# A change to a kernel

A Trainium2 kernel in Tile for eight cores. Each change is traced through the code before it is run; then its result is given, and at the end why.

## The inputs

From the reference program:

~~~python
kernel_name = 'mk_adj_ffn_d1_adj_r2_b35186'
~~~

The reference program's inputs, by name, type and shape, before any split over the cores:

~~~text
x: bfloat16 [10000, 128]
adj: bfloat16 [10000, 10000]
L0_gnn_item_feat: bfloat16 [10000, 128]
L0_gnn_W_item: bfloat16 [128, 128]
L0_gnn_b_item: bfloat16 [128]
L0_gnn_W_user: bfloat16 [128, 128]
L0_gnn_b_user: bfloat16 [128]
L0_ffn_Wg: bfloat16 [128, 8]
L0_ffn_bg: bfloat16 [8]
L0_ffn_bias: bfloat16 [8]
L0_ffn_W1: bfloat16 [8, 128, 256]
L0_ffn_b1: bfloat16 [8, 256]
L0_ffn_W2: bfloat16 [8, 256, 128]
L0_ffn_b2: bfloat16 [8, 128]
~~~

## The kernel

This version passes the check below.

~~~python
from contextlib import ExitStack
import concourse.tile as tile
from concourse import bass, mybir
from concourse.expressions import smax
from concourse.libnrt import CoreAddress, get_dma_mask_from_physical, logical_to_physical_core_id
BF = mybir.dt.bfloat16
F32 = mybir.dt.float32
U32 = mybir.dt.uint32
ACTF = mybir.ActivationFunctionType
ALU = mybir.AluOpType
POOL = mybir.EngineType.Pool
R = 1264
PRE = 112
QW = 2496
Q3 = 8720
N = 10000
EPS = 1e-5
GROUPS = [[0, 1], [2, 3], [4, 5], [6, 7], [8, 9]]
UNITS = [(0, 10), (10, 10), (20, 10), (30, 10)]
def input_shard_spec():
    return {}
def kernel(tc, ins, outs):
    import numpy as np
    nc = tc.nc
    adj, x, F = ins["adj"], ins["x"], ins["L0_gnn_item_feat"]
    out = outs[0]
    pid = nc.sync.partition_id()
    rowN = nc.sync.snap(pid * R, min_val=0, max_val=7 * R)
    rowP = nc.sync.snap(smax(pid * R - PRE, 0), min_val=0, max_val=7 * R - PRE)
    with ExitStack() as es:
        cpool = es.enter_context(tc.sbuf_pool(name="const", bufs=1))
        apool = es.enter_context(tc.sbuf_pool(name="adjp", bufs=6))
        tpool = es.enter_context(tc.sbuf_pool(name="tp", bufs=6))
        wpool = es.enter_context(tc.sbuf_pool(name="work", bufs=2))
        ps_g = es.enter_context(tc.psum_pool(name="psg", bufs=2))
        ps_h = es.enter_context(tc.psum_pool(name="psh", bufs=2))
        ps_y = es.enter_context(tc.psum_pool(name="psy", bufs=2))
        ps_m = es.enter_context(tc.psum_pool(name="psm", bufs=2))
        es.enter_context(tc.manual_schedule())
        def C(shape, dt, name):
            return cpool.tile(shape, dt, name=name)
        id_d = nc.inline_tensor(np.eye(128, dtype=mybir.dt.np(BF)), name="ident_d")
        io_d = nc.inline_tensor(np.tile(np.arange(8, dtype=np.float32), (128, 1)), name="iota_d")
        ident = C([128, 128], BF, "ident")
        iota = C([128, 8], F32, "iota")
        xt = C([128, 10, 128], BF, "xt")
        w2 = C([128, 2, 128], BF, "w2")
        ft = C([128, 40, 260], BF, "ft")
        bi = C([128, 128], BF, "bi")
        bu = C([1, 128], BF, "bu")
        ones = C([1, 128], BF, "ones")
        zer = C([128, 130], BF, "zer")
        brow = C([8, 256], BF, "brow")
        b2 = C([8, 128], BF, "b2")
        wg = C([128, 8], BF, "wg")
        gb2 = C([128, 2, 8], BF, "gb2")
        gb = C([128, 8], F32, "gb")
        W1 = C([128, 8, 256], BF, "W1")
        W2 = C([128, 8, 256], BF, "W2")
        at9 = [C([128, 4, 1280], BF, f"at9{c}") for c in range(2)]
        mhalf = C([128, 10], F32, "mhalf")
        nc.gpsimd.memset(mhalf[:], -0.5)
        nc.vector.memset(ft[:, :, 0:2], 1.0)
        nc.vector.memset(ft[:, :, 258:260], 1.0)
        nc.vector.memset(ones[:], 1.0)
        nc.vector.memset(zer[:], 0.0)
        for c in range(2):
            nc.gpsimd.memset(at9[c][:, 3, :].bitcast(U32), 0)
        recv = [C([128, 7, len(g) * 128], BF, f"recv{i}") for i, g in enumerate(GROUPS)]
        def urows(t):
            if t < 8:
                return (rowN + (t // 2) * 256 + t % 2, 2, 128)
            return (rowN + 1024, 1, 128) if t == 8 else (rowP, 1, PRE)
        nc.scalar.dma_start(out=ident[:], in_=id_d[:, :])
        nc.scalar.dma_start(out=w2[:, 0, :], in_=ins["L0_gnn_W_item"][:, :])
        nc.scalar.dma_start(out=w2[:, 1, :], in_=ins["L0_gnn_W_user"][:, :])
        def load_f(q):
            b0, nb = UNITS[q]
            for a in range(4):
                n = 9 if (q == 3 and a < 3) else nb
                c0 = a * QW + b0 * 64 if (a < 3 or b0 < 20) else Q3 + (b0 - 20) * 64
                nc.sync.dma_start(out=ft[32 * a:32 * a + 32, b0:b0 + n, 2:258],
                                    in_=F[c0:c0 + n * 64, :].rearrange("(b i t) d -> i b (t d)", i=32, t=2))
            if b0 == 20:
                nc.gpsimd.memset(ft[96:120, 20, :], 0.0)
        chunks = {}
        def load_chunk(t, c):
            at = apool.tile([128, 4, 1280], BF, name="at") if t < 9 else at9[c]
            r0, step, cnt = urows(t)
            for a in range(4):
                n = 1216 if (c == 1 and a < 3) else 1280
                c0 = a * QW + c * 1280 if (a < 3 or c == 0) else Q3
                if t < 9:
                    src = adj[bass.ds(r0, 128, step=step) if step > 1 else bass.ds(r0, 128), c0:c0 + n]
                    nc.sync.dma_start(out=at[32 * a:32 * a + 32, :, 0:n], in_=src.rearrange("(n u) j -> u n j", u=32))
                else:
                    src = adj[bass.ds(r0, 96), c0:c0 + n]
                    nc.sync.dma_start(out=at[32 * a:32 * a + 32, 0:3, 0:n], in_=src.rearrange("(n u) j -> u n j", u=32))
                    nc.sync.dma_start(out=at[32 * a:32 * a + 16, 3, 0:n], in_=adj[bass.ds(r0 + 96, 16), c0:c0 + n])
            chunks[t, c] = at
        load_f(0)
        for k in range(4):
            nc.sync.dma_start(out=xt[:, 2 * k:2 * k + 2, :], in_=x[bass.ds(rowN + 256 * k, 256), :].rearrange("(p j) d -> p j d", j=2))
        load_chunk(0, 0)
        load_f(1)
        nc.sync.dma_start(out=xt[:, 8, :], in_=x[bass.ds(rowN + 1024, 128), :])
        nc.vector.memset(xt[96:128, 9, :], 0.0)
        nc.sync.dma_start(out=xt[0:PRE, 9, :], in_=x[bass.ds(rowP, PRE), :])
        load_chunk(0, 1)
        load_f(2)
        load_f(3)
        nc.gpsimd.dma_start(out=bi[:], in_=ins["L0_gnn_b_item"][None, :].broadcast_to([128, 128]))
        nc.gpsimd.dma_start(out=bu[:], in_=ins["L0_gnn_b_user"][None, :])
        nc.gpsimd.dma_start(out=wg[:], in_=ins["L0_ffn_Wg"][:, :])
        nc.gpsimd.dma_start(out=gb2[:, 0, :], in_=ins["L0_ffn_bg"][None, :].broadcast_to([128, 8]))
        nc.gpsimd.dma_start(out=gb2[:, 1, :], in_=ins["L0_ffn_bias"][None, :].broadcast_to([128, 8]))
        nc.gpsimd.dma_start(out=iota[:], in_=io_d[:, :])
        nc.gpsimd.dma_start(out=brow[:], in_=ins["L0_ffn_b1"][:, :])
        nc.gpsimd.dma_start(out=b2[:], in_=ins["L0_ffn_b2"][:, :])
        WT = C([128, 2, 128], BF, "WT")
        p = ps_m.tile([128, 2, 128], BF, name="m_ps")
        for i in range(2):
            nc.tensor.transpose(p[:, i, :], w2[:, i, :], ident[:])
        nc.scalar.copy(out=WT[:], in_=p[:])
        b1T = C([128, 2, 8], F32, "b1T")
        xnT = C([128, 10, 128], BF, "xnT")
        def norm_stats(src, js, tag):
            nt = len(js)
            st = wpool.tile([128, nt, 6], F32, name=f"st{tag}")
            mv = wpool.tile([128, nt, 2], F32, name=f"mv{tag}")
            for i, j in enumerate(js):
                nc.vector.bn_stats(out=st[:, i, :], in_=src(j))
            for i in range(nt):
                nc.vector.bn_aggr(out=mv[:, i, :], in_=st[:, i, :])
            rs = wpool.tile([128, nt, 2], F32, name=f"rs{tag}")
            nc.gpsimd.tensor_scalar(out=mv[:, :, 1:2], in0=mv[:, :, 1:2], scalar1=EPS, scalar2=None, op0=ALU.add)
            nc.gpsimd.tensor_tensor(out=rs[:, :, 0:1], in0=mv[:, :, 1:2], in1=mhalf[:, 0:nt].unsqueeze(2), op=ALU.pow)
            nc.vector.scalar_tensor_tensor(out=rs[:, :, 1:2], in0=mv[:, :, 0:1], scalar=-1.0, in1=rs[:, :, 0:1], op0=ALU.mult, op1=ALU.mult)
            return rs
        def normalise(src, js, rs, tag):
            xn = wpool.tile([128, len(js), 128], BF, name=f"xn{tag}")
            for i, j in enumerate(js):
                nc.scalar.activation(out=xn[:, i, :], in_=src(j), func=ACTF.Identity, bias=rs[:, i, 1:2], scale=rs[:, i, 0:1])
            return xn
        def transpose_tiles(xn, n, dst):
            p = ps_m.tile([128, n, 128], BF, name="m_ps")
            for q in range(n):
                nc.tensor.transpose(p[:, q, :], xn[:, q, :], ident[:])
            nc.scalar.copy(out=dst, in_=p[:])
        def ln1_stages():
            st = []
            for js in ([0, 1, 2, 3], [4, 5, 6, 7], [8, 9]):
                d = {}
                def a(js=js, d=d):
                    d["rs"] = norm_stats(lambda j: xt[:, j, :], js, "a")
                    d["xn"] = normalise(lambda j: xt[:, j, :], js, d["rs"], "a")
                def b(js=js, d=d):
                    transpose_tiles(d["xn"], len(js), xnT[:, js[0]:js[-1] + 1, :])
                st += [a, b]
            def c():
                p = ps_m.tile([128, 2, 8], BF, name="m_ps")
                for k in range(2):
                    nc.tensor.transpose(p[:, k, :], brow[:, k:256:2], ident[0:8, 0:8])
                nc.scalar.copy(out=b1T[:], in_=p[:])
                nc.vector.tensor_add(out=gb[:], in0=gb2[:, 0, :], in1=gb2[:, 1, :])
            return st + [c]
        cc = es.enter_context(tc.collective(replica_groups=[list(range(8))], shared_outs=[r[:] for r in recv], sems=5))
        Ts = {}
        def transposes(t, q):
            at = chunks[t, q // 2]
            T = tpool.tile([128, 10, 4, 64], BF, name="T")
            s = (q % 2) * 640
            nb = 9 if q == 3 else 10
            nc.vector.transpose(T[:, 0:nb].rearrange("p b n u -> p n b u").bitcast(U32),
                                at[:, :, s:s + nb * 64].rearrange("p n (b u) -> p n b u", u=64).bitcast(U32))
            if q == 3:
                nc.vector.transpose(T[96:128, 9].bitcast(U32), at[96:128, :, 1216:1280].bitcast(U32))
            Ts[t, q] = T
        Gs = {}
        def matmuls(t, q):
            T = Ts[t, q]
            if q == 0:
                Gs[t] = ps_g.tile([128, 130], F32, name="G")
                nc.tensor.matmul(Gs[t][:], lhsT=zer[:, 0:128], rhs=zer[:], start=True, stop=False)
            G = Gs[t]
            for b in range(10):
                p0 = 96 if (q == 3 and b == 9) else 0
                v = T[p0:128, b].rearrange("p n (u t) -> p (n u) t", t=2)
                last = q == 3 and b == 9
                nc.tensor.matmul(G[:, 0:129], lhsT=v[:, :, 0], rhs=ft[p0:128, 10 * q + b, 1:130], start=False, stop=False)
                nc.tensor.matmul(G[:, 1:130], lhsT=v[:, :, 1], rhs=ft[p0:128, 10 * q + b, 130:259], start=False, stop=last)
        gsum = {}
        def drain(t):
            gt = wpool.tile([128, 128], BF, name=f"gt{t % 2}")
            nc.scalar.copy(out=gt[:], in_=Gs[t][:, 1:129])
            s = wpool.tile([128, 1], F32, name=f"s{t % 2}")
            nc.vector.reduce_sum(out=s[:], in_=Gs[t][:, 0:130:129], axis=mybir.AxisListType.X)
            gsum[t] = (gt, s)
        sent = {}
        def store(g, home, tgt):
            total = sum(bin(get_dma_mask_from_physical(logical_to_physical_core_id(home[0] + q, home[1]), tgt)).count("1") for q in range(1, 8))
            cc.wait_inc(cc.sems[g], total, acquire=[recv[g][:]])
            if g < 4:
                store_rows(R + 256 * g, 7, 256, recv[g][:])
            else:
                v = recv[g][:].rearrange("p s (j d) -> p s j d", j=2)
                store_rows(R + 1024, 7, 128, v[:, :, 0, :])
                store_rows(R - PRE, 7, 128, v[0:PRE, :, 1, :])
        def store_rows(r0, n, w, src):
            base = out[r0:N, :]
            dst = bass.AP(base.tensor, base.offset, [[w, src.shape[0]], [R * 128, n], [1, w]])
            nc.gpsimd.dma_start(out=dst, in_=src)
        def exchange(g, o):
            sent[g] = o
            for arm in tc.SwitchCoreId([POOL], n=128):
                r = arm.logical % 8
                home = arm.logical - r
                tgt = logical_to_physical_core_id(home, arm.node_id_4)
                if r:
                    peer = CoreAddress.from_physical(tgt)
                    mask = get_dma_mask_from_physical(arm.pa.phys, tgt)
                    cc.remote_dma(recv[g][:, r - 1, :], o[:].rearrange("p j d -> p (j d)"), remote_sem=cc.sems[g],
                                  pid=peer.pnc, routing_id=peer.rid, dma_engine_mask=mask)
                else:
                    if g == 0:
                        cc.wait_entry_barrier(synchronizes=[recv[0][:]])
                    if g < 4:
                        nc.gpsimd.dma_start(out=out[256 * g:256 * g + 256, :].rearrange("(p j) d -> p j d", j=2), in_=o[:])
                    else:
                        nc.gpsimd.dma_start(out=out[1024:1152, :], in_=o[:, 0, :])
                    for q in ([g - 1] if 0 < g < 4 else [3, 4] if g == 4 else []):
                        store(q, (home, arm.node_id_4), tgt)
        def post_stages(g, final):
            js = GROUPS[g]
            nt = len(js)
            U = nt * 128
            d = {}
            W = wpool.tile
            def p1():
                p = ps_m.tile([128, nt, 128], BF, name="m_ps")
                for i, t in enumerate(js):
                    nc.tensor.transpose(p[:, i, :], gsum[t][0][:], ident[:])
                d["gT"] = W([128, nt, 128], BF, name="gT")
                nc.scalar.copy(out=d["gT"][:], in_=p[:])
            def p2():
                p = ps_m.tile([128, nt, 128], F32, name="m_ps")
                z = W([128, nt, 128], F32, name="z")
                d["x1"] = W([128, nt, 128], F32, name="x1")
                for i, t in enumerate(js):
                    nc.tensor.matmul(p[:, i, :], lhsT=xnT[:, t, :], rhs=WT[:, 1, :], start=True, stop=False)
                    nc.tensor.matmul(p[:, i, :], lhsT=ones[:], rhs=bu[:], start=False, stop=False)
                    nc.tensor.matmul(p[:, i, :], lhsT=d["gT"][:, i, :], rhs=WT[:, 0, :], start=False, stop=True)
                for i, t in enumerate(js):
                    nc.vector.scalar_tensor_tensor(out=z[:, i, :], in0=bi[:], scalar=gsum[t][1][:, 0:1], in1=p[:, i, :], op0=ALU.mult, op1=ALU.add)
                nc.vector.scalar_tensor_tensor(out=d["x1"][:], in0=z[:], scalar=0.0, in1=xt[:, js[0]:js[-1] + 1, :], op0=ALU.max, op1=ALU.add)
            def p3():
                src = lambda i: d["x1"][:, i, :]
                rs = norm_stats(src, list(range(nt)), "b")
                d["xn2"] = normalise(src, list(range(nt)), rs, "b")
            def p4():
                d["xT2"] = W([128, nt, 128], BF, name="xT2")
                transpose_tiles(d["xn2"], nt, d["xT2"][:])
            def p5():
                p = ps_m.tile([128, nt, 8], F32, name="m_ps")
                for i in range(nt):
                    nc.tensor.matmul(p[:, i, :], lhsT=d["xT2"][:, i, :], rhs=wg[:], start=True, stop=True)
                L = W([128, nt, 8], F32, name="L")
                nc.vector.tensor_tensor(out=L[:], in0=p[:], in1=gb[:].unsqueeze(1).broadcast_to([128, nt, 8]), op=ALU.add)
                M8 = d["M8"] = W([128, nt, 8], F32, name="M8")
                I8 = d["I8"] = W([128, nt, 8], U32, name="I8")
                for i in range(nt):
                    nc.vector.max(out=M8[:, i, :], in_=L[:, i, :])
                    nc.vector.max_index(out=I8[:, i, :], in_max=M8[:, i, :], in_values=L[:, i, :])
            def p6():
                M8, I8 = d["M8"], d["I8"]
                ev = nc.vector if final else nc.gpsimd
                ws = W([128, nt, 4], F32, name="ws")
                ev.tensor_sub(out=ws[:, :, 0:1], in0=M8[:, :, 1:2], in1=M8[:, :, 0:1])
                nc.scalar.activation(out=ws[:, :, 3:4], in_=ws[:, :, 0:1], func=ACTF.Sigmoid)
                nc.scalar.activation(out=ws[:, :, 2:3], in_=ws[:, :, 0:1], func=ACTF.Sigmoid, scale=-1.0)
                IF = W([128, nt, 2], F32, name="IF")
                nc.vector.tensor_copy(out=IF[:], in_=I8[:, :, 0:2])
                cb = W([128, 2, nt, 8], F32, name="cb")
                nc.vector.tensor_tensor(out=cb[:], in0=iota[:].unsqueeze(1).unsqueeze(1).broadcast_to([128, 2, nt, 8]),
                                        in1=IF[:].rearrange("p n q -> p q n").unsqueeze(3).broadcast_to([128, 2, nt, 8]), op=ALU.is_equal)
                ev.tensor_tensor(out=cb[:], in0=cb[:], in1=ws[:, :, 2:4].rearrange("p n q -> p q n").unsqueeze(3).broadcast_to([128, 2, nt, 8]), op=ALU.mult)
                c = d["c"] = W([128, nt, 8], F32, name="c")
                ev.tensor_add(out=c[:], in0=cb[:, 0], in1=cb[:, 1])
                d["cbf"] = W([128, nt, 8], BF, name="cbf")
                ev.tensor_copy(out=d["cbf"][:], in_=c[:])
            def p7():
                p = ps_m.tile([8, nt, 128], BF, name="m_ps")
                for i in range(nt):
                    nc.tensor.transpose(p[:, i, :], d["cbf"][:, i, :], ident[:])
                d["cT"] = W([8, nt, 128], BF, name="cT")
                nc.scalar.copy(out=d["cT"][:], in_=p[:])
            def p8():
                p = ps_m.tile([128, nt, 128], F32, name="m_ps")
                for i in range(nt):
                    nc.tensor.matmul(p[:, i, :], lhsT=d["cT"][:, i, :], rhs=b2[:], start=True, stop=True)
                nc.vector.tensor_tensor(out=d["x1"][:], in0=d["x1"][:], in1=p[:], op=ALU.add)
                if not final:
                    d["ys"] = W([128, 8, nt, 128], BF, name="ys")
                d["o"] = W([128, nt, 128], BF, name="o")
            def ex(e):
                def run():
                    if e < 8:
                        ph = ps_h.tile([128, 2, U], F32, name="ph")
                        h = W([128, 2, U], BF, name="h")
                        for k in range(2):
                            nc.tensor.matmul(ph[:, k, :], lhsT=W1[:, e, k:256:2], rhs=d["xT2"][:].rearrange("p j u -> p (j u)"), start=True, stop=True)
                        for k in range(2):
                            nc.scalar.activation(out=h[:, k, :], in_=ph[:, k, :], func=ACTF.Relu, bias=b1T[:, k, e:e + 1], scale=1.0)
                        d["h", e] = h
                    if e > 0:
                        f = e - 1
                        h = d["h", f]
                        py = ps_y.tile([128, nt, 128], F32, name="py")
                        for i in range(nt):
                            for k in range(2):
                                nc.tensor.matmul(py[:, i, :], lhsT=h[:, k, 128 * i:128 * i + 128], rhs=W2[:, f, 128 * k:128 * k + 128], start=(k == 0), stop=(k == 1))
                        for i in range(nt):
                            c = d["c"][:, i, f:f + 1]
                            if final:
                                nc.vector.scalar_tensor_tensor(out=(d["o"] if f == 7 else d["x1"])[:, i, :], in0=py[:, i, :], scalar=c,
                                                               in1=d["x1"][:, i, :], op0=ALU.mult, op1=ALU.add)
                            else:
                                nc.scalar.activation(out=d["ys"][:, f, i, :], in_=py[:, i, :], func=ACTF.Copy, scale=c)
                return run
            def fin():
                if not final:
                    ys = d["ys"]
                    for w in (4, 2, 1):
                        nc.gpsimd.tensor_add(out=ys[:, 0:w], in0=ys[:, 0:w], in1=ys[:, w:2 * w])
                    nc.gpsimd.tensor_add(out=d["o"][:], in0=d["x1"][:], in1=ys[:, 0])
            def send():
                exchange(g, d["o"])
            return [p1, p2, p3, p4, p5, p6, p7, p8] + [ex(e) for e in range(9)] + [fin, send]
        units = [(t, q) for g in GROUPS for t in g for q in range(4)]
        pending = ln1_stages()
        left = 4
        transposes(*units[0])
        transposes(*units[1])
        loads = [(t, c) for g in GROUPS for t in g for c in range(2)][2:]
        for u, (t, q) in enumerate(units):
            if u % 2 == 0 and loads:
                load_chunk(*loads.pop(0))
            if u == 4:
                nc.sync.dma_start(out=W1[:], in_=ins["L0_ffn_W1"][:, :, :].rearrange("e d h -> d e h"))
                nc.sync.dma_start(out=W2[:], in_=ins["L0_ffn_W2"][:, :, :].rearrange("e (p c) d -> p e (c d)", c=2))
            if u + 2 < len(units):
                transposes(*units[u + 2])
            matmuls(t, q)
            n = -(-len(pending) // left) if left > 0 else len(pending)
            for _ in range(n):
                pending.pop(0)()
            left -= 1
            if q == 3:
                drain(t)
                g = next(i for i, js in enumerate(GROUPS) if t in js)
                if t == GROUPS[g][-1]:
                    assert not pending
                    pending = post_stages(g, g == len(GROUPS) - 1)
                    left = 7
        for s in pending:
            s()
~~~

## The check

Each version is built for the chip and then run in the instruction-level simulator with its race detector on. The run must end, and the outputs must be finite and agree with the reference within bounds. A version can fail by a data race, a semaphore race, a deadlock, NaN or inf, wrong values, a read of memory that it has not written, or a refusal by the build. The simulator fills memory that was never written with NaN and refuses most reads of bytes that still belong to an earlier tile. Tile gives a tile its slot at its first write; tiles of one tag take their slots in the order in which the code first writes them, while other ready work may be reordered; a deadlock over slots is found when the kernel is built.

## Change 1, to the kernel above

~~~diff
--- before.py
+++ after.py
@@ -15,7 +15,7 @@
 Q3 = 8720
 N = 10000
 EPS = 1e-5
-GROUPS = [[0, 1], [2, 3], [4, 5], [6, 7], [8, 9]]
+GROUPS = [[0, 1], [2, 3], [4, 5], [6, 7], [8], [9]]
 UNITS = [(0, 10), (10, 10), (20, 10), (30, 10)]
 def input_shard_spec():
     return {}
@@ -27,11 +27,14 @@
     pid = nc.sync.partition_id()
     rowN = nc.sync.snap(pid * R, min_val=0, max_val=7 * R)
     rowP = nc.sync.snap(smax(pid * R - PRE, 0), min_val=0, max_val=7 * R - PRE)
+    pid_a = nc.scalar.partition_id()
+    rowA = nc.scalar.snap(pid_a * R, min_val=0, max_val=7 * R)
+    rowPA = nc.scalar.snap(smax(pid_a * R - PRE, 0), min_val=0, max_val=7 * R - PRE)
     with ExitStack() as es:
         cpool = es.enter_context(tc.sbuf_pool(name="const", bufs=1))
         apool = es.enter_context(tc.sbuf_pool(name="adjp", bufs=6))
         tpool = es.enter_context(tc.sbuf_pool(name="tp", bufs=6))
-        wpool = es.enter_context(tc.sbuf_pool(name="work", bufs=2))
+        wpool = es.enter_context(tc.sbuf_pool(name="work", bufs=3))
         ps_g = es.enter_context(tc.psum_pool(name="psg", bufs=2))
         ps_h = es.enter_context(tc.psum_pool(name="psh", bufs=2))
         ps_y = es.enter_context(tc.psum_pool(name="psy", bufs=2))
@@ -64,13 +67,11 @@
         nc.vector.memset(ft[:, :, 258:260], 1.0)
         nc.vector.memset(ones[:], 1.0)
         nc.vector.memset(zer[:], 0.0)
-        for c in range(2):
-            nc.gpsimd.memset(at9[c][:, 3, :].bitcast(U32), 0)
         recv = [C([128, 7, len(g) * 128], BF, f"recv{i}") for i, g in enumerate(GROUPS)]
         def urows(t):
             if t < 8:
                 return (rowN + (t // 2) * 256 + t % 2, 2, 128)
-            return (rowN + 1024, 1, 128) if t == 8 else (rowP, 1, PRE)
+            return (rowN + 1024, 1, 128) if t == 8 else (rowP, 1, 128)
         nc.scalar.dma_start(out=ident[:], in_=id_d[:, :])
         nc.scalar.dma_start(out=w2[:, 0, :], in_=ins["L0_gnn_W_item"][:, :])
         nc.scalar.dma_start(out=w2[:, 1, :], in_=ins["L0_gnn_W_user"][:, :])
@@ -84,31 +85,36 @@
             if b0 == 20:
                 nc.gpsimd.memset(ft[96:120, 20, :], 0.0)
         chunks = {}
-        def load_chunk(t, c):
-            at = apool.tile([128, 4, 1280], BF, name="at") if t < 9 else at9[c]
+        def load_part(t, c, o, w):
+            if (t, c) not in chunks:
+                chunks[t, c] = apool.tile([128, 4, 1280], BF, name="at") if t < 9 else at9[c]
+            at = chunks[t, c]
             r0, step, cnt = urows(t)
             for a in range(4):
-                n = 1216 if (c == 1 and a < 3) else 1280
-                c0 = a * QW + c * 1280 if (a < 3 or c == 0) else Q3
-                if t < 9:
-                    src = adj[bass.ds(r0, 128, step=step) if step > 1 else bass.ds(r0, 128), c0:c0 + n]
-                    nc.sync.dma_start(out=at[32 * a:32 * a + 32, :, 0:n], in_=src.rearrange("(n u) j -> u n j", u=32))
-                else:
-                    src = adj[bass.ds(r0, 96), c0:c0 + n]
-                    nc.sync.dma_start(out=at[32 * a:32 * a + 32, 0:3, 0:n], in_=src.rearrange("(n u) j -> u n j", u=32))
-                    nc.sync.dma_start(out=at[32 * a:32 * a + 16, 3, 0:n], in_=adj[bass.ds(r0 + 96, 16), c0:c0 + n])
-            chunks[t, c] = at
+                n = min(w, (1216 if (c == 1 and a < 3) else 1280) - o)
+                c0 = o + (a * QW + c * 1280 if (a < 3 or c == 0) else Q3)
+                src = adj[bass.ds(r0, 128, step=step) if step > 1 else bass.ds(r0, 128), c0:c0 + n]
+                nc.sync.dma_start(out=at[32 * a:32 * a + 32, :, o:o + n], in_=src.rearrange("(n u) j -> u n j", u=32))
+        def load_chunk(t, c):
+            if t in (0, 9):
+                for o in (0, 640):
+                    load_part(t, c, o, 640)
+            else:
+                load_part(t, c, 0, 1280)
+        load_part(0, 0, 0, 640)
         load_f(0)
+        load_part(0, 0, 640, 640)
         for k in range(4):
-            nc.sync.dma_start(out=xt[:, 2 * k:2 * k + 2, :], in_=x[bass.ds(rowN + 256 * k, 256), :].rearrange("(p j) d -> p j d", j=2))
-        load_chunk(0, 0)
+            nc.scalar.dma_start(out=xt[:, 2 * k:2 * k + 2, :], in_=x[bass.ds(rowA + 256 * k, 256), :].rearrange("(p j) d -> p j d", j=2))
+        nc.scalar.dma_start(out=xt[:, 8, :], in_=x[bass.ds(rowA + 1024, 128), :])
+        nc.scalar.dma_start(out=xt[:, 9, :], in_=x[bass.ds(rowPA, 128), :])
         load_f(1)
-        nc.sync.dma_start(out=xt[:, 8, :], in_=x[bass.ds(rowN + 1024, 128), :])
-        nc.vector.memset(xt[96:128, 9, :], 0.0)
-        nc.sync.dma_start(out=xt[0:PRE, 9, :], in_=x[bass.ds(rowP, PRE), :])
-        load_chunk(0, 1)
+        load_part(0, 1, 0, 640)
         load_f(2)
+        load_part(0, 1, 640, 640)
         load_f(3)
+        load_chunk(1, 0)
+        load_chunk(1, 1)
         nc.gpsimd.dma_start(out=bi[:], in_=ins["L0_gnn_b_item"][None, :].broadcast_to([128, 128]))
         nc.gpsimd.dma_start(out=bu[:], in_=ins["L0_gnn_b_user"][None, :])
         nc.gpsimd.dma_start(out=wg[:], in_=ins["L0_ffn_Wg"][:, :])
@@ -135,7 +141,8 @@
             rs = wpool.tile([128, nt, 2], F32, name=f"rs{tag}")
             nc.gpsimd.tensor_scalar(out=mv[:, :, 1:2], in0=mv[:, :, 1:2], scalar1=EPS, scalar2=None, op0=ALU.add)
             nc.gpsimd.tensor_tensor(out=rs[:, :, 0:1], in0=mv[:, :, 1:2], in1=mhalf[:, 0:nt].unsqueeze(2), op=ALU.pow)
-            nc.vector.scalar_tensor_tensor(out=rs[:, :, 1:2], in0=mv[:, :, 0:1], scalar=-1.0, in1=rs[:, :, 0:1], op0=ALU.mult, op1=ALU.mult)
+            nc.gpsimd.tensor_scalar(out=mv[:, :, 0:1], in0=mv[:, :, 0:1], scalar1=-1.0, scalar2=None, op0=ALU.mult)
+            nc.gpsimd.tensor_tensor(out=rs[:, :, 1:2], in0=mv[:, :, 0:1], in1=rs[:, :, 0:1], op=ALU.mult)
             return rs
         def normalise(src, js, rs, tag):
             xn = wpool.tile([128, len(js), 128], BF, name=f"xn{tag}")
@@ -164,7 +171,7 @@
                 nc.scalar.copy(out=b1T[:], in_=p[:])
                 nc.vector.tensor_add(out=gb[:], in0=gb2[:, 0, :], in1=gb2[:, 1, :])
             return st + [c]
-        cc = es.enter_context(tc.collective(replica_groups=[list(range(8))], shared_outs=[r[:] for r in recv], sems=5))
+        cc = es.enter_context(tc.collective(replica_groups=[list(range(8))], shared_outs=[r[:] for r in recv], sems=len(GROUPS)))
         Ts = {}
         def transposes(t, q):
             at = chunks[t, q // 2]
@@ -177,13 +184,13 @@
                 nc.vector.transpose(T[96:128, 9].bitcast(U32), at[96:128, :, 1216:1280].bitcast(U32))
             Ts[t, q] = T
         Gs = {}
-        def matmuls(t, q):
+        def matmuls(t, q, half):
             T = Ts[t, q]
-            if q == 0:
+            if q == 0 and half == 0:
                 Gs[t] = ps_g.tile([128, 130], F32, name="G")
                 nc.tensor.matmul(Gs[t][:], lhsT=zer[:, 0:128], rhs=zer[:], start=True, stop=False)
             G = Gs[t]
-            for b in range(10):
+            for b in range(5 * half, 5 * half + 5):
                 p0 = 96 if (q == 3 and b == 9) else 0
                 v = T[p0:128, b].rearrange("p n (u t) -> p (n u) t", t=2)
                 last = q == 3 and b == 9
@@ -194,7 +201,8 @@
             gt = wpool.tile([128, 128], BF, name=f"gt{t % 2}")
             nc.scalar.copy(out=gt[:], in_=Gs[t][:, 1:129])
             s = wpool.tile([128, 1], F32, name=f"s{t % 2}")
-            nc.vector.reduce_sum(out=s[:], in_=Gs[t][:, 0:130:129], axis=mybir.AxisListType.X)
+            j2 = wpool.tile([128, 2], F32, name=f"sj{t % 2}")
+            nc.scalar.activation(out=j2[:], in_=Gs[t][:, 0:130:129], func=ACTF.Copy, accum_out=s[:])
             gsum[t] = (gt, s)
         sent = {}
         def store(g, home, tgt):
@@ -202,10 +210,10 @@
             cc.wait_inc(cc.sems[g], total, acquire=[recv[g][:]])
             if g < 4:
                 store_rows(R + 256 * g, 7, 256, recv[g][:])
+            elif g == 4:
+                store_rows(R + 1024, 7, 128, recv[g][:])
             else:
-                v = recv[g][:].rearrange("p s (j d) -> p s j d", j=2)
-                store_rows(R + 1024, 7, 128, v[:, :, 0, :])
-                store_rows(R - PRE, 7, 128, v[0:PRE, :, 1, :])
+                store_rows(R - PRE, 7, 128, recv[g][0:PRE])
         def store_rows(r0, n, w, src):
             base = out[r0:N, :]
             dst = bass.AP(base.tensor, base.offset, [[w, src.shape[0]], [R * 128, n], [1, w]])
@@ -226,9 +234,9 @@
                         cc.wait_entry_barrier(synchronizes=[recv[0][:]])
                     if g < 4:
                         nc.gpsimd.dma_start(out=out[256 * g:256 * g + 256, :].rearrange("(p j) d -> p j d", j=2), in_=o[:])
-                    else:
+                    elif g == 4:
                         nc.gpsimd.dma_start(out=out[1024:1152, :], in_=o[:, 0, :])
-                    for q in ([g - 1] if 0 < g < 4 else [3, 4] if g == 4 else []):
+                    for q in ([g - 1] if 0 < g < 5 else [4, 5] if g == 5 else []):
                         store(q, (home, arm.node_id_4), tgt)
         def post_stages(g, final):
             js = GROUPS[g]
@@ -299,9 +307,6 @@
                 for i in range(nt):
                     nc.tensor.matmul(p[:, i, :], lhsT=d["cT"][:, i, :], rhs=b2[:], start=True, stop=True)
                 nc.vector.tensor_tensor(out=d["x1"][:], in0=d["x1"][:], in1=p[:], op=ALU.add)
-                if not final:
-                    d["ys"] = W([128, 8, nt, 128], BF, name="ys")
-                d["o"] = W([128, nt, 128], BF, name="o")
             def ex(e):
                 def run():
                     if e < 8:
@@ -335,32 +340,57 @@
                     nc.gpsimd.tensor_add(out=d["o"][:], in0=d["x1"][:], in1=ys[:, 0])
             def send():
                 exchange(g, d["o"])
-            return [p1, p2, p3, p4, p5, p6, p7, p8] + [ex(e) for e in range(9)] + [fin, send]
-        units = [(t, q) for g in GROUPS for t in g for q in range(4)]
-        pending = ln1_stages()
-        left = 4
-        transposes(*units[0])
-        transposes(*units[1])
-        loads = [(t, c) for g in GROUPS for t in g for c in range(2)][2:]
-        for u, (t, q) in enumerate(units):
-            if u % 2 == 0 and loads:
-                load_chunk(*loads.pop(0))
-            if u == 4:
-                nc.sync.dma_start(out=W1[:], in_=ins["L0_ffn_W1"][:, :, :].rearrange("e d h -> d e h"))
-                nc.sync.dma_start(out=W2[:], in_=ins["L0_ffn_W2"][:, :, :].rearrange("e (p c) d -> p e (c d)", c=2))
-            if u + 2 < len(units):
-                transposes(*units[u + 2])
-            matmuls(t, q)
-            n = -(-len(pending) // left) if left > 0 else len(pending)
-            for _ in range(n):
-                pending.pop(0)()
-            left -= 1
-            if q == 3:
-                drain(t)
-                g = next(i for i, js in enumerate(GROUPS) if t in js)
-                if t == GROUPS[g][-1]:
-                    assert not pending
-                    pending = post_stages(g, g == len(GROUPS) - 1)
-                    left = 7
-        for s in pending:
-            s()
+            def p23():
+                p2()
+                p3()
+            def p56():
+                if not final:
+                    d["ys"] = W([128, 8, nt, 128], BF, name="ys")
+                d["o"] = W([128, nt, 128], BF, name="o")
+                p5()
+                p6()
+            k = nt / 2
+            st = [(p1, 0.07 * nt, 0.5), (p23, 0.2 * nt, 1.8 + 0.7 * nt), (p4, 0.07 * nt, 0.5), (p56, 0.05 * nt, 0.0),
+                  (ex(0), 0.27 * k, 2.2), (p7, 0.07 * nt, 0.3), (ex(1), 0.54 * k, 0.4), (p8, 0.07 * nt, 0.4)]
+            st += [(ex(e), 0.54 * k, 0.3 + 0.9 * k) for e in range(2, 9)]
+            return st + [(fin, 0.0, 0.0), (send, 0.0, 0.0)]
+        hus = [(t, q, h) for t in range(10) for q in range(4) for h in range(2)]
+        loads = [(t, c) for t in range(2, 10) for c in range(2)]
+        active = [[0.0, [(f, 0.2, 0.8) for f in ln1_stages()]]]
+        transposes(0, 0)
+        transposes(0, 1)
+        now, nu = 0.0, 0
+        since = 0
+        while hus or active:
+            ready = [a for a in active if a[0] <= now]
+            if hus and (not ready or since == 0):
+                t, q, h = hus.pop(0)
+                u = 4 * t + q
+                if h == 0:
+                    if u % 2 == 0 and loads:
+                        load_chunk(*loads.pop(0))
+                    if u == 2:
+                        nc.sync.dma_start(out=W1[:], in_=ins["L0_ffn_W1"][:, :, :].rearrange("e d h -> d e h"))
+                        nc.sync.dma_start(out=W2[:], in_=ins["L0_ffn_W2"][:, :, :].rearrange("e (p c) d -> p e (c d)", c=2))
+                    if u + 2 < 40:
+                        transposes((u + 2) // 4, (u + 2) % 4)
+                matmuls(t, q, h)
+                now += 0.69
+                since = 1
+                if q == 3 and h == 1:
+                    drain(t)
+                    g = next(i for i, js in enumerate(GROUPS) if t in js)
+                    if t == GROUPS[g][-1]:
+                        active.append([now + 0.5, post_stages(g, g >= 4)])
+            else:
+                if not ready:
+                    ready = [min(active, key=lambda a: a[0])]
+                    now = ready[0][0]
+                a = ready[0]
+                f, cost, lat = a[1].pop(0)
+                f()
+                now += cost
+                a[0] = now + lat
+                since = 1 if cost < 0.3 else 0
+                if not a[1]:
+                    active.remove(a)
~~~

### Trace

1. Hunks in order.
- `GROUPS` becomes six groups; `recv4` and `recv5` are `[128, 7, 128]`.
- `pid_a`, `rowA`, `rowPA` are new registers on `nc.scalar`.
- Pool `work` goes from `bufs=2` to `bufs=3`.
- The `at9` memset goes; `urows(9)` returns 128 rows.
- `load_part` splits chunk loads by columns; `xt` loads move to `nc.scalar`; the `xt` tile-9 memset goes; tile 1 is loaded before the loop.
- `norm_stats` moves a product to `nc.gpsimd`.
- `sems=len(GROUPS)`.
- `matmuls` takes `half`.
- `drain` sums with `accum_out` into `s`, with a new tag `sj`.
- `store` and `exchange` treat groups 4 and 5 apart.
- `ys`/`o` tile() calls move to `p56`; stages are reordered; a cost-driven loop emits them.

2. Does `bufs=3` fit? Bytes per partition. Const: `ft` 20800, two `at9` 20480, `recv` 4*3584 + 2*1792 = 17920, `W1`+`W2` 8192, `xt`+`xnT` 5120, the rest about 3360; near 75900. `at` is 6*10240 = 61440, `T` 6*5120 = 30720. One set of work tags: `ys` 4096, `x1`, `z`, `h` and `xna` 1024 each, six of 512 (`xnb`, `gT`, `xT2`, `cT`, `o`, and the two `gt` together), small ones about 900; near 12160. Three sets give 36480. The total is about 204500. The Trainium skill's SBUF page gives about 208 KiB usable, 212992, so about 8 KiB is left. PSUM still has four tags of two banks, at most 2 KiB each: eight banks.

3. Are the column pieces right? For c=1, a<3, o=640: `n = min(640, 1216 - 640)` = 576, c0 = 640 + a*2496 + 1280. For a=3, c=1: c0 = 640 + 8720, n = 640, ending at 10000. For w=1280, o=0, c=1, a=0: n = 1216. Unit q=3 reads 640 to 1216 on all partitions and 1216:1280 only on 96:128, which a=3 writes. The unwritten strip stays unread.

4. Who writes the bytes the removed memsets covered? `src.rearrange("(n u) j -> u n j", u=32)` with 128 rows fills n=0..3 of `at9`; `xt[:, 9, :]` receives 128 rows. The largest row is 7*1264 - 112 + 128 = 8864, inside 10000; `rowA + 1024` ends at 8848 + 1152 = 10000. The additional 16 rows are real data, and `recv[g][0:PRE]` drops them at the store. No NaN source remains.

5. Are the scalar registers legal? `rowA` comes from `nc.scalar` and is used only in `nc.scalar.dma_start`; the skill's DMA page lists ACT as an HWDGE issuer. `urows` still uses `rowN` only under `nc.sync`.

6. `norm_stats`: `mv[:, :, 0:1]` is written by `bn_aggr`, negated in place on Pool, then multiplied by `rs[:, :, 0:1]` into `rs[:, :, 1:2]`. All operands are SBUF, the bias remains -mean*rstd, and each read is tracked by Tile. It holds.

7. `drain`: `in_=Gs[t][:, 0:130:129]` is two PSUM columns read by ScalarE, which may read PSUM; `s` is F32, `j2` is written in full. Copy plus accumulation gives column 0 + column 129, as the reduction did. The activation tables page says the accumulator output adds the fp32 results along the free dim.

8. Split matmuls: half 0 does b=0..4, half 1 b=5..9; `if q == 0 and half == 0` creates G once, and b=9 in q=3 carries `stop`. Stages may run between the halves, but their tiles lie in other banks, so their `start=True` cannot clear G's bits. Inside `py`, i=0 closes before i=1 starts.

9. The loop. First trip: now=0, since=0, so a matmul half goes out, now 0.69. Next an ln1 stage, now 0.89, next ready at 1.69. Seven stages end near 8, before tile 1 drains at 11 or later, so `xnT`, `b1T` and `gb` precede group 0's `p23`. At u=0 `transposes(0,2)` finds chunk (0,1); at u=6 `transposes(2,0)` finds (2,0), loaded at u=0. Chunk (9,1) loads at u=30, before u=36. `W1` and `W2` load at u=2, before any `ex(0)`. An empty `hus` with nothing ready takes the `min` branch, so the loop ends.

10. Stage order: `ex(1)` now precedes `p8`. For a final group `ex(1)` does x1 += py*c, then `p8` does x1 += p, and `ex(8)` writes `o` last. Addition commutes apart from fp32 rounding. `c` comes from `p56` before `ex(1)`; `cT` from `p7` before `p8`. For other groups `ys` is separate and `fin` follows all.

11. Can slots deadlock? A two-tile group spans about 21 model units or more and groups start about 17 apart, so two overlap, and groups 3, 4, 5 overlap at the end. `x1`, `xT2` and `c` need three slots and have three. `h` is tighter: with three groups each holding one `h`, a further `ex` needs a fourth. Say the order is A0, B0, C0, A1. The Relu writing A1 waits for a slot. PE issues ph(A1), then py(A0); py(A0) reads A0, not A1, so it can run and release A0. ph(A1) needs only a `ph` slot released by earlier Relus, and py(A0) a `py` slot released by earlier ACT or DVE work. There is no cycle.

12. `at`: four chunks before the loop, then one per two units. The seventh, at u=4, waits for chunk (0,0), whose transposes were emitted before u=0. `T` has six slots and about three live. `gt0` and `gt1` are read by `p1`, soon after the drain of the group's last tile. All close.

13. Exchange: core 0 runs `store` for g-1 at g=1..4 and for 4 and 5 at g=5, so each of the six semaphores is waited for once. Should send(4) be emitted before send(3), core 0 waits for `sems[3]` while peers send without waiting on core 0; no cycle. Each `recv[g]` has its own semaphore. Group 5 lands at 1152 + q*1264 for 112 rows, group 4 at 2288 + q*1264 for 128 rows; these are disjoint from core 0's 0 to 1152. Core 0's own tile 9 is unused.

14. Shapes with nt=1: `mhalf[:, 0:1].unsqueeze(2)`, `[128, 2, 1, 8]` broadcasts and `[8, 1, 128]` transposes stay consistent; `recv[4][:, r - 1, :]` is `[128, 128]`, matching `o` flattened.

15. Weighing. No certain fault stands. The riskiest points are the fourth live `h` under three interleaved groups, closed by py(A0) not depending on A1, and the SBUF total, closed with about 8 KiB left. The forecast is that the version passes.

Verdict before the run: it passes the check (chance of passing: 82 in 100).

### Result

The version passed the check.

## Why change 1 passed

A near version deadlocked:

~~~text
concourse.bass_interp.DeadlockException: Deadlock detected!
Tile x1_2255 (needed by I-2260, InstTensorScalarPtr from kernel.py::263) is waiting for a slot of tag 'x1' (without tag= or offset=, a tile's tag is its name) of pool 'work' (bufs=2); all of that tag's slots are held by x1_1469, x1_2058.
If the tiles on a line above must be live at the same time, raise bufs= for their tag or give some of them another tag.
Core 0, ins I-2263, InstBNStats from kernel.py::138 deadlocked waiting for instruction I-2260, InstTensorScalarPtr from kernel.py::263 to complete in instruction I-2263
[cut]
~~~

From that version to this one:

~~~diff
--- before.py
+++ after.py
@@ -35,5 +35,5 @@
         apool = es.enter_context(tc.sbuf_pool(name="adjp", bufs=6))
         tpool = es.enter_context(tc.sbuf_pool(name="tp", bufs=6))
-        wpool = es.enter_context(tc.sbuf_pool(name="work", bufs=2))
+        wpool = es.enter_context(tc.sbuf_pool(name="work", bufs=3))
         ps_g = es.enter_context(tc.psum_pool(name="psg", bufs=2))
         ps_h = es.enter_context(tc.psum_pool(name="psh", bufs=2))
@@ -392,5 +392,5 @@
                 now += cost
                 a[0] = now + lat
-                since = 0
+                since = 1 if cost < 0.3 else 0
                 if not a[1]:
                     active.remove(a)
~~~

The riskiest place is the tail. Groups 4 and 5 are the single tiles 8 and 9, so `post_stages` for three groups can be in flight together, and each holds an `x1` from `p2` until `fin` or `ex(8)`. The near version shows this breaking. With `bufs=2` its message says `x1_2255`, needed by I-2260, waits for a slot while `x1_1469` and `x1_2058` hold both, and the BNStats I-2263 waits behind I-2260. These are likely the `scalar_tensor_tensor` that writes `d["x1"]` and the following `bn_stats` of the same group. By the code, an older two-tile group reads its `x1` last in `fin` on Pool, after `ex(8)` on Scalar. Work of that kind emitted after the stuck group's `norm_stats` and `normalise` waits in the Pool and Scalar queues behind steps that need the stuck `bn_stats`, so likely neither older group can release its `x1`.

The rule comes from the message: tiles of one tag that must be live together need that many slots. `bufs=3` on the `work` pool supplies the third slot. The other differing line, `since = 1 if cost < 0.3 else 0`, lets another ready stage follow a cheap one before the next matmul half. Likely this makes groups finish earlier and overlap less. Each line alone is not run, so its share is not separated. The larger pool still fits: about 204500 bytes against about 208 KiB.

On a chip. No chip run of this version is shown, and a pass in the simulator leaves that open.

The trace in hindsight. Step 11 decided it: `x1` "need three slots and have three", the tag the near version ran out of. Step 15 ranks `h` above `x1` as riskiest, while the near run stopped on `x1`. Step 9 is false: "Seven stages end near 8". By the loop's costs, stages end at 0.89, 2.47, 4.05, 5.63, 7.21, 8.79 and 10.37. Tile 1 drains at 16*0.69 + 7*0.2 = 12.44, so its conclusion stands. Step 11 names only groups 3, 4 and 5 as a three-way overlap; by the loop's costs group 4's `p23` is also emitted a few matmul halves before group 2's `fin`, so groups 2, 3 and 4 hold an `x1` together first, and three slots still suffice. The result settles the doubts about the `h` slots and the space total, at the build.

To carry over. When a software-pipelined loop in a manual schedule lets short work groups start before earlier ones finish, count how many groups hold each pool tag at once and compare that with `bufs`.
